# A change to a kernel

A Trainium2 kernel in raw Bass. Each change is traced through the code before it is run; then its result is given, and at the end why.

## The inputs

From the reference program:

~~~python
kernel_name = 'mk_gnn_resnorm_d4_gnn_r32_3d069d'
~~~

The reference program's inputs, by name, type and shape:

~~~text
x: float32 [3125, 96]
src: int32 [103125]
dst: int32 [103125]
edge_type_8: int32 [103125]
L0_gnn_gamma: float32 [11]
L1_gnn_qW: float32 [96, 96]
L1_gnn_kW: float32 [96, 96]
L1_gnn_vW: float32 [96, 96]
L2_gnn_weights: float32 [2, 8, 8, 12, 12]
L2_gnn_loop_w: float32 [2, 96, 96]
L2_gnn_bias: float32 [2, 96]
L3_gnn_W0: float32 [2, 96, 96]
L3_gnn_b0: float32 [2, 96]
L3_gnn_W1: float32 [2, 96, 96]
L3_gnn_b1: float32 [2, 96]
L3_gnn_W2: float32 [2, 192, 96]
L3_gnn_b2: float32 [2, 96]
~~~

## The kernel

This version passes the check below. Parts that the changes do not touch are left out, as marked.

~~~python
import math
from contextlib import ExitStack
import concourse.bass as bass
from concourse import mybir
F32 = mybir.dt.float32
F16 = mybir.dt.float16
BF16 = mybir.dt.bfloat16
I32 = mybir.dt.int32
U16 = mybir.dt.uint16
I16 = mybir.dt.int16
ALU = mybir.AluOpType
ACT = mybir.ActivationFunctionType
AX_X = mybir.AxisListType.X
P = 128
N = 3125
D = 96
NT = -(-N // P)
NP = NT * P
LAST = N - (NT - 1) * P
E = 103125
GCH = 13
NCH = -(-E // (P * GCH)) * GCH
HP = P // 2
NHALF = 2 * NCH
GROW = NCH // GCH
QROW = NHALF // GCH
STEPS = 10
DW = 16
WPT = P // DW
NW = NP // DW
SW = DW // 2
WPS = P // SW
NWS = NP // SW
WC = NT * SW
GRP = 3
PAIR = 2 * GRP
NCHP = -(-NCH // GRP) * GRP
DQ = 2 * DW
NQ = P // DQ
H = 4
# ... lines 41 to 52 left out
TD = NT - GT
# ... lines 54 to 58 left out
class Chain:
    def __init__(self, eng, sem):
        self.eng, self.sem, self.n = eng, sem, 0
    def __call__(self, ins):
        self.n += 1
        ins.then_inc(self.sem, 1)
        self.eng.wait_ge(self.sem, self.n)
        return self.n
def gnn_kernel(nc, a, out):
    with ExitStack() as top:
        def new_sb(ctx):
            return lambda name, shape, dt: ctx.enter_context(nc.sbuf_tensor(name, shape, dt))
        in_use = []
        def sem(name):
            in_use.append(nc.alloc_semaphore(name=name))
            return in_use[-1]
# ... lines 75 to 78 left out
        sb = new_sb(top)
        c_dram = nc.dram_tensor("c_dram", [NT, P, NP], F16, kind="Internal").ap()
        ct_dram = nc.dram_tensor("ct_dram", [NT, P, NP], F16, kind="Internal").ap()
        code_dram = nc.dram_tensor("code_dram", [NT, P, NQ, NT, DQ], U16, kind="Internal").ap()
# ... lines 83 to 88 left out
        rdeg = sb("rdeg", [P, NT], F32)
# ... lines 90 to 94 left out
        wqk = sb("wqk", [P, 2 * D], F32)
# ... lines 96 to 102 left out
        ct = ct_ctx.enter_context(nc.sbuf_tensor("ct", [P, NT, NT, P], F16))
        l0_ctx = ExitStack()
        sb = new_sb(l0_ctx)
        gam = sb("gam", [P, STEPS + 1], F32)
        dinv = sb("dinv", [P, NT], F32)
        gi = sb("gi", [NT, 2], I32)
        onehots = sb("onehots", [P, max(2 * PAIR * (P + WC), NT * 2 * D + 4 * D)], F16)
        u = [onehots[:, 0:NT * 2 * D].rearrange("p (t k d) -> p t k d", k=2, d=D)]
        power = sb("xpower", [P, 1], F32)
        scale = sb("xscale", [P, 2], F32)
        xall = sb("xall", [P, 1], F32)
# ... lines 114 to 128 stand in the diff
        deg = wqk[:, 89:89 + NT]
        identh = wqk[:, 0:64].bitcast(F16)
        with ExitStack() as ph:
            sb = new_sb(ph)
            s_in = sem("setup_in")
            s_pool = sem("setup_pool")
            s_dve = sem("setup_dve")
            s_pe = sem("setup_pe")
            s_tab = sem("setup_tab")
            words = lambda t, n: ct[0:QROW, t:t + 2, :, :].rearrange("p a s d -> p (a s d)").bitcast(F32)[:, 0:n]
            dst_cm = words(4, GCH * HP).bitcast(I32).rearrange("r (c p) -> r c p", p=HP)
            src_em, dst_em, typ_em = (ct[:, t:t + 1, :, :].rearrange("p a s d -> p (a s d)").bitcast(I32)[:, 0:NCH] for t in (6, 7, 8))
            place = ct[:, 0:2, :, :].rearrange("p a s d -> p (a s d)").bitcast(F32)[:, 0:2 * NCH].rearrange("p (k c) -> p k c", k=2)
            cmm = sb("cmm", [QROW, GCH, 2], F32)
            lent = onehots[:].bitcast(F32)
# ... lines 144 to 150 stand in the diff
            mc, mi = by_tile[:, 32:32 + WPS + 1], by_tile[:, 64:64 + WPS + 1].bitcast(I32)
            low = by_tile[:, 96:96 + WPS]
            assert 2 * WPS <= 32
            s_edge = sem("setup_edge")
# ... lines 155 to 161 stand in the diff
                    e.dma_start(dst_em[:], a["dst_em"]).then_inc(s_dst, 16)
                    e.dma_start(src_em[:], a["src_em"]).then_inc(s_src, 16)
                    e.dma_start(typ_em, a["typ_em"]).then_inc(s_typ, 16)
                    e.dma_start(dst_cm, a["dst_cm"].rearrange("r c p -> (r c p)").rearrange("(q c p) -> q c p", c=GCH, p=HP)).then_inc(s_in, 16)
                    e.wait_ge(s_in, 16)
                    e.dma_start(x[:], a["x_pt"]).then_inc(s_x_in, 16)
                    e.dma_start(gam[:], a["gamma"].partition_broadcast(P)).then_inc(s_x_in, 16)
# ... lines 169 to 185 stand in the diff
                    c(e.iota(starts, [[SW, NWS]], base=0, channel_multiplier=0, allow_small_or_imprecise_dtypes=True))
                    c(e.iota(cfwd[:], [[1, GCH]], base=1, channel_multiplier=GCH, allow_small_or_imprecise_dtypes=True))
                    c(e.iota(cbwd[:], [[-1, GCH]], base=NHALF, channel_multiplier=-GCH, allow_small_or_imprecise_dtypes=True))
                    c(e.memset(edge_col[:, NCH:NCHP], -1.0e6))
# ... lines 190 to 198 stand in the diff
                    c(e.tensor_copy(identh[:], ident[:]))
                    c(e.memset(padrow[:], 1.0))
                    c(e.affine_select(out=padrow[:], in_=padrow[:], compare_op=ALU.is_ge, fill=0.0,
                                      base=-N, pattern=[[P, NT]], channel_multiplier=1))
                @block.vector
                def _(e):
# ... lines 205 to 208 left out
                    c(e.tensor_scalar(place[:, 1, :], dst_em[:], float(WC - SW), None, ALU.mult))
# ... lines 210 to 217 left out
                    e.tensor_scalar(edge_sv[:, 0:NCH, 1].bitcast(I16), typ_em, float(1 << 11), float(15 << 10), ALU.mult, ALU.add).then_inc(s_edge, 1)
# ... lines 219 to 224 left out
                    def reached(k, bound, compare, weight):
                        for at in range(GCH):
                            ins = e.tensor_scalar(hits[:, k, at, :], starts, bound[:, at:at + 1], weight[:, at:at + 1],
# ... lines 228 to 268 left out
                    e.tensor_copy(mi[:, 0:WPS], mc[:, 0:WPS]).then_inc(s_tab, 1)
# ... lines 270 to 273 left out
                def _(e):
                    e.wait_ge(s_pool, IDENT)
                    for k in range(2):
                        e.wait_ge(s_dve, FIRST_HALF[k])
                        for w in range(WPS):
                            mm = e.transpose(turned[:, k, w, 0:QROW], best[:, k, :, w], ident[0:QROW, 0:QROW])
                        mm.then_inc(s_pe, 1)
# ... lines 281 to 284 left out
        def load_relations(e, of, s_load):
# ... lines 286 to 291 left out
            e.dma_start(bd[D:D + 1, 0, HW2:], a["bias"][of:of + 1, :]).then_inc(s_load, 16)
        LOADS = 2 * NB + 2
        def load(e, ap, least, most):
            return nc.values_load(ap, engines=[e.engine], min_val=least, max_val=most,
                                  skip_runtime_bounds_check_because="the tables hold tiles and chunks that exist")
        ROUND = 7
# ... lines 298 to 304 stand in the diff
            s_code = sem("cnt_code")
            s_one = sem("cnt_one")
            s_hot = sem("cnt_hot")
            s_used = sem("cnt_used")
            s_full = sem("cnt_full")
            s_out = sem("cnt_out")
            s_turn = sem("cnt_turn")
            s_turn_out = sem("cnt_turn_out")
            s_row_out = sem("cnt_row_out")
            s_ct_out = sem("cnt_ct_out")
            s_stored = [sem(f"cnt_stored{k}") for k in range(2)]
            s_zero = sem("cnt_zero")
            s_prep, s_xt, s_xone, s_xall, s_xread, s_gtab, s_gtab_in = (
# ... lines 318 to 325 stand in the diff
            words = [flat[:, a:b] for a, b in ((0, NP // 2), (NP // 2, NP // 2 + NT * DQ), (NP // 2 + NT * DQ, NP))]
            srchot = twos(words[2].bitcast(F16)[:, 0:2 * PAIR * P])
            hot = twos(onehots[:, 2 * PAIR * P:2 * PAIR * (P + WC)])
            chunk_of = lambda v, k, j: v[:, k, j // 2, :, j % 2]
            zero = onehots[:, NT * 2 * D:NT * 2 * D + P]
            crow = words[0].bitcast(F16)
            stage = words[1].bitcast(U16).rearrange("p (k s d) -> p k s d", k=2, s=NT)
            counts = ph.enter_context(nc.psum_tensor("counts", [P, RING, 512], F32))
            codes = ph.enter_context(nc.psum_tensor("codes", [P, RING, 512], F32))
            turn = [ph.enter_context(nc.psum_tensor(f"turn{k}", [P, ROUND + 1, P], F16)) for k in range(2)]
            def groups_of(e, t):
                return load(e, tile_tab[0:1, bass.ds(t, 1), WPS], 1, NCHP // GRP)
            def three(e, name):
                regs = [e.alloc_register(f"cnt_{name}_{k}") for k in ("done", "past", "free")]
                for r in regs:
# ... lines 341 to 373 stand in the diff
                    e.memset(zero, 0.0).then_inc(s_zero, 1)
                    e.wait_ge(s_xt, 1)
                    e.tensor_reduce(xone[:], counts[0:1, 2, 0:P], AX_X, ALU.max).then_inc(s_xone, 1)
                    n, past, free = three(e, "dve")
                    every = lambda v, m: v.unsqueeze(1).to_broadcast([P, GRP, m, 2])
                    each = lambda v, m: v.rearrange("p (g c) -> p g c", c=2).unsqueeze(2).to_broadcast([P, GRP, m, 2])
                    def tile(t):
                        groups = groups_of(e, t)
                        for w in range(WPT):
                            k = w % 2
                            e.reg_mov(free, past)
                            e.reg_mov(past, n)
# ... lines 386 to 395 stand in the diff
                                                ALU.mult).then_inc(s_code, 1)
                                e.reg_add(n, n, 1)
                                e.reg_mov(free, n)
                    def degrees(i):
                        ts = PARTS[i]
                        e.wait_ge(s_turn_out, NR * ts.stop + 2)
                        c(e.tensor_reduce(deg[:, ts], dacc[:, ts, :], AX_X, ALU.add))
                        c(e.tensor_scalar(dinv[:, ts], deg[:, ts], 1.0, None, ALU.max))
                        c(e.tensor_scalar(some[:, ts], deg[:, ts], 1.0, None, ALU.min))
                        e.reciprocal(rdeg[:, ts], dinv[:, ts]).then_inc(s_sq, 1)
                    def rows_scaled(i):
                        ts = PARTS[i]
                        e.wait_ge(s_sqo, i + 1)
# ... lines 409 to 422 left out
                    e.wait_ge(s_used, e.snap(n) + 1)
# ... lines 424 to 441 left out
                def _(e):
                    e.sem_inc(s_used, 1)
# ... lines 444 to 446 left out
                    def window(t, w, groups, first):
                        b, k = w % RING, w % 2
                        before = max(v for v in range(w - WPT, w) if v % WPT % RING == b)
                        if first and w == 2:
                            e.wait_ge(s_xread, 1)
                        if not first or before >= 0:
                            e.wait_ge(s_out, t * WPT + (before + 1))
                        for bank in (codes, counts):
                            e.matmul(bank[:, b, 0:2], zero, zero[:, 0:2], start=True, stop=False, skip_group_check=True)
                        with e.Fori(0, groups):
                            e.wait_ge(s_hot, e.snap(n) + 1)
# ... lines 458 to 461 left out
                            e.wait_ge(s_code, e.snap(n) + 2)
# ... lines 463 to 468 left out
                        e.matmul(codes[:, b, 0:2], zero, zero[:, 0:2], start=False, stop=True, skip_group_check=True).then_inc(s_full, 1)
                    def turn_round(t, q):
                        e.wait_ge(s_turn_out, t * NR + (q + 1))
                        if q == 0:
                            e.wait_ge(s_out, t * WPT + WPT)
                        for s in range(*rounds[q]):
                            mm = e.transpose(turn[q % 2][:, s - rounds[q][0], :],
                                             ct[:, bass.ds(t, 1), s, :].rearrange("p o d -> p (o d)"), identh[:])
                        mm.then_inc(s_turn, 1)
                    def tile(t, first):
                        groups = groups_of(e, t)
                        for w in range(WPT):
                            window(t, w, groups, first)
                            if not first and w in turned_after:
                                turn_round(t - 1, turned_after[w])
# ... lines 484 to 490 stand in the diff
                    for q in range(NR):
                        turn_round(NT - 1, q)
                @block.scalar
                def _(e):
                    e.wait_ge(s_xall, 1)
                    e.activation(xall[:], codes[:, 2, 0:1], ACT.Copy).then_inc(s_xread, 1)
                    def window_out(t, w, first):
                        q, h = w // 2, w % 2
                        if h == 0 and (q >= 2 or not first):
                            e.wait_ge(s_stored[q % 2], t * 32 + q // 2 * 16)
                        e.wait_ge(s_full, t * WPT + (w + 1))
                        sums = lambda bank: bank[:, w % RING, 0:2 * WC].rearrange("p (h s d) -> p h s d", h=2, d=SW)
                        e.activation(ct[:, bass.ds(t, 1), :, w * DW:(w + 1) * DW].rearrange("p o s (h d) -> p h (o s) d", h=2),
                                     sums(counts), ACT.Copy)
                        e.activation(stage[:, q % 2, :, h * DW:(h + 1) * DW].rearrange("p s (h d) -> p h s d", h=2),
                                     sums(codes), ACT.Copy).then_inc(s_out, 1)
                    def row_out(t, q, first):
                        if q == 0 and not first:
                            e.wait_ge(s_row_out, t * 16)
                        e.wait_ge(s_turn, t * NR + (q + 1))
# ... lines 511 to 533 stand in the diff
                        if q == 0:
                            root(1)
# ... lines 536 to 556 stand in the diff
        edge_ctx.close()
        def bcast(v, n=D):
            return v.unsqueeze(2).to_broadcast([P, NT, n])
        def fill_and_load(e_block, name, dest, s_one, clear, load, more=None):
            @e_block.gpsimd
            def _(e):
                for k, tensor in enumerate(clear):
                    e.memset(tensor, 0.0).then_inc(s_one, 1)
                    e.wait_ge(s_one, k + 1)
                e.memset(dest[D:D + 1, :], 1.0).then_inc(s_one, 1)
                e.wait_ge(s_one, len(clear) + 1)
                if more:
                    more(e)
            s_load = sem(name + "_load")
            @e_block.sync
            def _(e):
                if clear:
                    e.wait_ge(s_one, len(clear))
                loads = load(e, s_load)
                if loads:
                    e.wait_ge(s_load, 16 * loads)
        def norm_and_turn_phase(name, dest, clear, load, more=None):
            G = NT // 5
            tiles = lambda g: slice(5 * g, 5 * g + 5)
            with ExitStack() as ph:
# ... lines 582 to 585 left out
                s_dve, s_mean, s_sq, s_var, s_std, s_x, s_mm, s_out, s_one = (
                    sem(f"{name}_{k}") for k in ("dve", "mean", "sq", "var", "std", "x", "mm", "out", "one"))
                with nc.Block() as block:
                    fill_and_load(block, name, dest, s_one, clear, load, more)
                    @block.vector
                    def _(e):
                        c = Chain(e, s_dve)
                        for i in range(G + 2):
# ... lines 594 to 596 left out
                            if 0 <= i - 1 < G:
                                g = i - 1
                                e.wait_ge(s_sq, 5 * g + 5)
# ... lines 600 to 609 left out
                    def _(e):
                        for i in range(G + 3):
                            if i < G:
                                e.wait_ge(s_mean, i + 1)
                                for t in range(5 * i, 5 * i + 5):
                                    if t:
                                        e.wait_ge(s_sq, t)
                                    e.activation(sq[:], x[:, t, :], ACT.Square, bias=st[:, 0, t:t + 1],
                                                 accum_out=st[:, 1, t:t + 1]).then_inc(s_sq, 1)
                            if 0 <= i - 1 < G:
                                g = i - 1
                                e.wait_ge(s_var, g + 1)
                                e.activation(st[:, 2, tiles(g)], st[:, 1, tiles(g)], ACT.Sqrt).then_inc(s_std, 1)
                            if i >= 3:
                                g = i - 3
                                e.wait_ge(s_mm, g + 1)
                                e.activation(dest[0:D, 5 * g * P:(5 * g + 5) * P],
                                             banks[g % 3][0:D, 0:5, :].rearrange("p a b -> p (a b)"), ACT.Copy).then_inc(s_out, 1)
                    @block.tensor
                    def _(e):
                        for g in range(G):
                            e.wait_ge(s_x, 5 * g + 5)
                            if g >= 3:
                                e.wait_ge(s_out, g - 2)
                            for o in range(5):
                                mm = e.transpose(banks[g % 3][0:D, o, :], x[:, 5 * g + o, :], ident[:])
                            mm.then_inc(s_mm, 1)
        with ExitStack() as ph:
# ... lines 638 to 656 left out
            s_code = [sem(f"l0_code{k}") for k in range(2)]
            s_odd, s_fold, s_read, s_any = (sem("l0_" + k) for k in ("odd", "fold", "read", "any"))
            s_mean, s_nsq, s_var, s_std, s_dn, s_xn, s_mm, s_out = (
# ... lines 660 to 669 left out
            with nc.Block() as block:
                @block.sync
                def _(e):
                    e.wait_ge(s_row_out, 16 * NT)
                    e.wait_ge(s_ct_out, 16 * NT)
                    for k in range(2):
                        e.wait_ge(s_stored[k], 32 * NT)
                    e.wait_ge(s_gtab_in, 16)
                    def load_code(t, c, read_before):
                        if read_before is not None:
                            e.wait_ge(s_read, read_before)
                        e.dma_start(code[:, c % 2, :].bitcast(U16), code_dram[bass.ds(t, 1), :, :, :, :].rearrange("o p q s d -> (o p) (q s d)")
                                    ).then_inc(s_code[c % 2], 16)
# ... lines 683 to 694 left out
                def _(e):
                    e.memset(wmax[:], 0.0).then_inc(s_pre, 1)
                    e.wait_ge(s_wmax, 2)
                    e.partition_all_reduce(wtop[:], wmax[:], P, bass.bass_isa.ReduceOp.max).then_inc(s_wtop, 1)
                    e.wait_ge(s_wtop, 1)
                @block.tensor
                def _(e):
                    e.sem_inc(s_u, NT)
                    e.sem_inc(s_free, RS)
                    def turn(g):
                        e.wait_ge(s_xn, 5 * g + 5)
                        if g:
                            e.wait_ge(s_out, g)
# ... lines 708 to 731 left out
                def _(e):
# ... lines 733 to 739 left out
                    def digits(c, k, before):
                        if k == 0:
                            e.wait_ge(s_code[c % 2], before * 8 + 16 * (c // 2 + 1))
                            e.wait_ge(s_read, before + (c + 1))
                            e.scalar_tensor_tensor(code[:, c % 2, :], code[:, c % 2, :], 1, code[:, c % 2, :],
                                                   ALU.logical_shift_right, ALU.bitwise_and).then_inc(s_odd, 1)
                        else:
                            e.wait_ge(s_odd, before + (c + 1))
                            front, back = code[:, c % 2, 0:NP // 4], code[:, c % 2, NP // 4:]
                            e.tensor_tensor(front, front, back, ALU.bitwise_or).then_inc(s_fold, 1)
                            e.wait_ge(s_fold, before + (c + 1))
# ... lines 751 to 835 left out
                def _(e):
                    def tile(n, t, par):
                        e.wait_ge(s_s, n + 1)
                        e.activation(u[1 - par][:, t, 0, :], S[:, (par + t) % 2, :], ACT.Copy,
                                     scale=rdeg[:, t:t + 1]).then_inc(s_hi, 1)
# ... lines 841 to 877 left out
        def transpose_phase(name, source, dest, clear, load, relu=False):
            with ExitStack() as ph:
                s_mm, s_out, s_one = sem(name + "_mm"), sem(name + "_out"), sem(name + "_one")
                banks = [ph.enter_context(nc.psum_tensor(f"{name}_bank{k}", [P, 4, P], F32)) for k in range(4)]
                groups = [(g, min(NT, g + 4)) for g in range(0, NT, 4)]
# ... lines 883 to 885 left out
                    def _(e):
                        for n, (g0, g1) in enumerate(groups):
                            if n >= 4:
                                e.wait_ge(s_out, n - 3)
                            for t in range(g0, g1):
                                mm = e.transpose(banks[n % 4][0:D, t - g0, :], source[:, t, :], ident[:])
                            mm.then_inc(s_mm, 1)
                    @block.vector
                    def _(e):
                        for n, (g0, g1) in enumerate(groups):
                            e.wait_ge(s_mm, n + 1)
                            turned = banks[n % 4][0:D, 0:g1 - g0, :].rearrange("p a b -> p (a b)")
                            if relu:
                                e.tensor_scalar(dest[0:D, g0 * P:g1 * P], turned, 0.0, None, ALU.max).then_inc(s_out, 1)
                            else:
                                e.tensor_copy(dest[0:D, g0 * P:g1 * P], turned).then_inc(s_out, 1)
        rel_ctx = ExitStack()
        sb = new_sb(rel_ctx)
# ... lines 904 to 952 left out
                    def _(e):
                        e.memset(v[:, :, :, DH:DH + 1], 1.0).then_inc(s_z, 1)
                        e.memset(v[:, :, :, DH + 1:], 0.0).then_inc(s_z, 1)
                        e.wait_ge(s_z, 2)
                        e.memset(bmost[:], 0.0).then_inc(s_z, 1)
                        e.wait_ge(s_z, 3)
                    @block.sync
                    def _(e):
                        e.dma_start(vw[:], a["vW"]).then_inc(s_vw, 16)
                        for j in range(CR):
                            load_counts(e, 0, j)
                        store_piece(e, 0)
                        load_copies(e, 0)
                        store_piece(e, 1)
                        load_copies(e, 1)
                        store_piece(e, 2)
# ... lines 969 to 984 left out
                    def _(e):
                        for b in range(NQB):
                            for k in (1, 0):
                                n = 2 * b + 1 - k
                                e.wait_ge(s_qk, n + 1)
                                e.activation(high[k][:, b * QB:(b + 1) * QB], banks[n % RB][0:D, 0:QB], ACT.Copy,
                                             scale=scale[0:D, k:k + 1]).then_inc(s_hi, 1)
# ... lines 992 to 1039 left out
                    def _(e):
                        load_copies(e, 2)
                        for j in range(CR, NT):
                            e.wait_ge(s_pr, j - CR + 1 + UR)
                            load_counts(e, 0, j)
                        with e.Fori(1, NQB) as b:
                            for j in range(NT):
                                e.wait_ge(s_pr, b * NT + (j - CR + 1 + UR))
                                load_counts(e, b, j)
# ... lines 1049 to 1148 left out
        with ExitStack() as ph:
# ... lines 1150 to 1153 left out
            ones = sb("ones", [2, P], F32)
# ... lines 1155 to 1164 left out
            base = sb("base", [P, NT], F32)
# ... lines 1166 to 1200 left out
            for layer in range(2):
# ... lines 1202 to 1251 left out
                if layer == 0:
                    with ExitStack() as ph:
# ... lines 1254 to 1256 left out
                        rec = sb("rec", [P, 5, H], F32)
                        res = spare[:, 4 * (HW2 + D):4 * (HW2 + D) + 10 * D].bitcast(F32).rearrange("p (t d) -> p t d", d=D)
                        bank = ph.enter_context(nc.psum_tensor("ln1_bank", [P, 8, 512], F32))
                        table = [bank[:, 2 * k:2 * k + 2, :] for k in range(3)]
# ... lines 1261 to 1265 left out
                        s_att, s_read, s_mean, s_sq, s_var, s_std, s_x, s_one = (
                            sem("ln1_" + k) for k in ("att", "read", "mean", "sq", "var", "std", "x", "one"))
                        with nc.Block() as block:
                            @block.sync
                            def _(e):
                                load_edges(e)
                                for t in range(SLOTS):
                                    load_code(e, t)
                                for t in range(NT):
                                    e.wait_ge(s_lo, t + 1)
                                    store_table(e, t)
                            @block.gpsimd
                            def _(e):
                                e.memset(most[:], 0.0).then_inc(s_one, 1)
                                e.wait_ge(s_one, 1)
                                e.memset(ones[:], 1.0).then_inc(s_one, 1)
                                e.wait_ge(s_one, 2)
                                e.wait_ge(s_x, NT)
                                constants(e)
# ... lines 1285 to 1386 left out
                            def _(e):
# ... lines 1388 to 1394 left out
                                def root(g):
                                    e.wait_ge(s_var, g + 1)
                                    e.activation(st[:, 2, tiles(g)], st[:, 1, tiles(g)], ACT.Sqrt).then_inc(s_std, 1)
# ... lines 1398 to 1424 left out
                else:
                    with ExitStack() as tb:
                        bank = tb.enter_context(nc.psum_tensor("ht1_bank", [P, 8, 512], F32))
                        table = [bank[:, 2 * k:2 * k + 2, :] for k in range(3)]
# ... lines 1429 to 1432 left out
                            def _(e):
                                for t in range(SLOTS):
                                    load_code(e, t)
                                for t in range(NT):
                                    e.wait_ge(s_lo, t + 1)
                                    store_table(e, t)
                            @block.gpsimd
                            def _(e):
                                s_xadd = sem(nm + "xadd")
                                for g in range(G):
                                    e.wait_ge(s_hi, 5 * g + 5)
                                    e.tensor_tensor(x[:, tiles(g), :], x[:, tiles(g), :], hn[:, tiles(g), :], ALU.add).then_inc(s_xadd, 1)
                                    e.wait_ge(s_xadd, g + 1)
# ... lines 1446 to 1485 left out
                            def _(e):
                                for g in range(G):
                                    e.wait_ge(s_turn, g + 1)
                                    e.activation(ht[0:D, 5 * g * P:(5 * g + 5) * P], turned[g % 2][0:D, :], ACT.Relu).then_inc(s_ht, 1)
                                e.wait_ge(s_sc, 1)
                                for t in range(NT):
                                    high_out(e, table[t % 3], t)
                with ExitStack() as ga:
                    s_free, s_acc = (sem(nm + k) for k in ("free", "acc"))
# ... lines 1495 to 1497 left out
                    EARLY = 4
# ... lines 1499 to 1501 left out
                    bank = ga.enter_context(nc.psum_tensor(nm + "bank", [P, 8, 512], F32))
# ... lines 1503 to 1507 left out
                    GROUPS = [(g, k) for g in range(GT) for k in range(SLOTS)]
                    due = [min(len(GROUPS), math.floor((t + 1) * len(GROUPS) / TD - 0.5)) for t in range(TD)] + [len(GROUPS)]
# ... lines 1510 to 1516 left out
                    def chunk_at(e, first, group):
                        return nc.s_assert_within(e.snap(first + group * GG), 0, NCHG - GG,
                                                  skip_runtime_bounds_check_because="the table's first chunk leaves room for all groups")
# ... lines 1520 to 1523 left out
                    with nc.Block() as block:
                        @block.sync
                        def _(e):
                            if layer == 0:
                                load_relations(e, 1, s_load)
                            for t in range(SLOTS, TD):
                                e.wait_ge(s_mask, (t - SLOTS + 1) * R)
                                load_code(e, t)
                        @block.gpsimd
                        def _(e):
# ... lines 1534 to 1556 left out
                            for g in range(GT):
                                first = first_chunk(e, g)
# ... lines 1559 to 1567 left out
                        def _(e):
# ... lines 1569 to 1586 left out
                            def group(g, k):
                                late, since = g // EARLY, g % EARLY
# ... lines 1589 to 1626 left out
                        def _(e):
# ... lines 1628 to 1646 left out
                            past = [counter(e, f"dve_past{k}", 0) for k in range(2)]
# ... lines 1648 to 1652 left out
                            def rest_added(b):
                                for t in range(5 * b, min(TD, 5 * b + 5)):
                                    ins = e.scalar_tensor_tensor(goal[:, t, :], rest[:, b, (t % 5) * D:(t % 5 + 1) * D], rds[:, t:t + 1],
                                                                 goal[:, t, :], ALU.mult, ALU.add)
                                ins.then_inc(s_rest, 1)
                            def one_hots(g, first, at, k, n):
# ... lines 1659 to 1661 left out
                                for j in range(GG):
                                    ins = e.tensor_scalar(goh[:, k, j, :], lane[:], grel[:, k, j:j + 1], 2.0 ** -14,
                                                          ALU.is_equal, ALU.mult)
                                ins.then_inc(s_goh[k], 1)
                            def group(g, k):
                                first = first_chunk(e, g)
# ... lines 1668 to 1710 left out
        ct = ct_ctx.enter_context(nc.sbuf_tensor("ct_again", [P, NT, NT, P], F16))
        with ExitStack() as ph:
# ... lines 1713 to 1745 left out
            GROUPS = [(0, 5), (5, 10), (10, 15), (15, 20), (20, 23), (23, 25)]
# ... lines 1747 to 1750 left out
            with ExitStack() as blk:
                ubank = [blk.enter_context(nc.psum_tensor(nm + f"u{k}", [P, 512], F32)) for k in range(G)]
                sums = [blk.enter_context(nc.psum_tensor(nm + f"sums{k}", [P, 512], F32)) for k in range(RS)]
                rows = [b[:, 0:5 * D].rearrange("p (t d) -> p t d", d=D) for b in ubank]
# ... lines 1755 to 1761 left out
                s_mean, s_sq, s_var, s_std, s_x = (sem("ln2_" + k) for k in ("mean", "sq", "var", "std", "x"))
# ... lines 1763 to 1770 left out
                with nc.Block() as block:
# ... lines 1772 to 1788 left out
                    def _(e):
                        e.memset(b2, 0.0).then_inc(s_one, 1)
                        e.wait_ge(s_one, 1)
                        e.memset(ones3[:], 1.0).then_inc(s_one, 1)
# ... lines 1793 to 1897 left out
                    def _(e):
# ... lines 1899 to 1939 left out
                        def tile(layer, t):
                            e.wait_ge(s_sum[layer], t + 1)
                            c(e.tensor_reduce(S3[:, t % 2, :], sums[t % RS][:, 0:2 * D].rearrange("p (k d) -> p d k", k=2),
                                              AX_X, ALU.add))
                            e.scalar_tensor_tensor(y[:, t, :], S3[:, t % 2, :], scale[:, 1:2], sums[t % RS][:, 2 * D:3 * D],
                                                   ALU.mult, ALU.add).then_inc(s_y[layer], 1)
                        def step(layer, g, k):
# ... lines 1947 to 1969 left out
                            if k == 4 and layer == 1:
                                e.wait_ge(s_std2, g + 1)
                                c(e.reciprocal(stat[:, 3, ts], stat[:, 2, ts]))
                                for t in range(t0, t1):
                                    ins = e.tensor_scalar(x[:, t, :], x[:, t, :], stat[:, 0, t:t + 1], stat[:, 3, t:t + 1],
# ... lines 1975 to 2023 left out
                        def root(s_from, s_to, g, t0, t1):
                            e.wait_ge(s_from, g + 1)
                            e.activation(stat[:, 2, t0:t1], stat[:, 1, t0:t1], ACT.Sqrt).then_inc(s_to, 1)
# ... lines 2027 to 2127 left out
~~~

## The check

Each version is built for the chip and then run in the instruction-level simulator with its race detector on. The run must end, and the outputs must be finite and agree with the reference within bounds. A version can fail by a data race, a semaphore race, a deadlock, NaN or inf, wrong values, a read of memory that it has not written, or a refusal by the build. The simulator fills memory that was never written with NaN and refuses most reads of bytes that still belong to an earlier tile.

## Change 1, to the kernel above

~~~diff
--- before.py
+++ after.py
@@ -114,15 +114,16 @@
         edge_ctx = ExitStack()
         sb = new_sb(edge_ctx)
         tile_tab = sb("tile_tab", [1, NT, WPS + 1], I32)
-        iota = sb("iota", [P, WC, 2], F16)
+        iota = sb("iota", [P, GRP, WC, 2], F16)
         edges = sb("edges", [P, 4 * NCHP], F32)
-        edge_col = edges[:, 0:2 * NCHP]
-        edge_sv = edges[:, 2 * NCHP:].bitcast(F16).rearrange("p (c k) -> p c k", k=2)
+        edge_rec = edges[:].rearrange("p (c k) -> p c k", k=2)
+        edge_col = edge_rec[:, :, 1]
+        edge_sv = edges[:].bitcast(F16).rearrange("p (c k) -> p c k", k=4)[:, :, 0:2]
         val = edges[:, 0:NT * D].rearrange("p (t d) -> p t d", d=D)
-        woff = onehots[:, 2 * PAIR * (P + WC):2 * PAIR * (P + WC) + 2 * NWS].bitcast(F32)
-        assert 2 * PAIR * (P + WC) + 2 * NWS <= NT * 2 * D
+        woff = onehots[:, 2 * PAIR * (P + WC):2 * PAIR * (P + WC) + 2 * NW].bitcast(F32)
+        assert 2 * PAIR * (P + WC) + 2 * NW <= NT * 2 * D
         gc = sb("gc", [NT, 2], F32)
-        ones = sb("ones_row", [1, P], F32)
+        ones = onehots[0:1, NT * 2 * D + P:NT * 2 * D + 3 * P].bitcast(F32)
         xpart = sb("xpart", [P, 6], F32)
         xone = sb("xone", [1, 1], F32)
         some = wqk[:, 64:64 + NT]
@@ -144,7 +145,7 @@
             starts = onehots[0:QROW, 0:NWS]
             best = lent[0:QROW, NWS // 2:NWS // 2 + 2 * NWS].rearrange("q (k t w) -> q k t w", k=2, w=WPS)
             cfwd = sb("cfwd", [QROW, GCH], F32)
-            cbwd = sb("cbwd", [QROW, GCH], F32)
+            cbwd = ct[0:QROW, 14, :, :].rearrange("p s d -> p (s d)").bitcast(F32)[:, 0:GCH]
             hits = ct[0:QROW, 9:13, :, :].rearrange("p a s d -> p (a s d)")[:, 0:2 * GCH * NWS].rearrange("p (k c w) -> p k c w", k=2, w=NWS)
             by_tile = ct[0:NT, 13, :, :].rearrange("p s d -> p (s d)").bitcast(F32)
             mb = by_tile[:, 0:2 * WPS].rearrange("p (k w) -> p k w", k=2)
@@ -155,7 +156,7 @@
             s_shift = sem("setup_shift")
             s_x_in, s_dst, s_src, s_typ = (sem("setup_" + k) for k in ("x_in", "dst", "src", "typ"))
             turned = ph.enter_context(nc.psum_tensor("setup_turned", [NT, 2, WPS, P], F32))
-            MARGINS, IDENT, FIRST_HALF = 7, 12, [0, 0]
+            MARGINS, IDENT, FIRST_HALF = 7, 14, [0, 0]
             with nc.Block() as block:
                 @block.sync
                 def _(e):
@@ -169,17 +170,15 @@
                     e.wait_ge(s_edge, 1)
                     e.wait_ge(s_pool, MARGINS)
                     late = NCHP + NCH
-                    e.dma_start(edge_col[0:HP, NCHP:late], edge_col[HP:P, 0:NCH]).then_inc(s_shift, 16)
-                    e.dma_start(edge_col[HP:P, NCHP:late - 1], edge_col[0:HP, 1:NCH]).then_inc(s_shift, 16)
-                    e.dma_start(edge_sv[0:HP, NCHP:late, :].rearrange("p c k -> p (c k)"),
-                                edge_sv[HP:P, 0:NCH, :].rearrange("p c k -> p (c k)")).then_inc(s_shift, 16)
-                    e.dma_start(edge_sv[HP:P, NCHP:late - 1, :].rearrange("p c k -> p (c k)"),
-                                edge_sv[0:HP, 1:NCH, :].rearrange("p c k -> p (c k)")).then_inc(s_shift, 16)
+                    e.dma_start(edge_rec[0:HP, NCHP:late, :].rearrange("p c k -> p (c k)"),
+                                edge_rec[HP:P, 0:NCH, :].rearrange("p c k -> p (c k)")).then_inc(s_shift, 16)
+                    e.dma_start(edge_rec[HP:P, NCHP:late - 1, :].rearrange("p c k -> p (c k)"),
+                                edge_rec[0:HP, 1:NCH, :].rearrange("p c k -> p (c k)")).then_inc(s_shift, 16)
                     e.wait_ge(s_tab, 1)
                     e.dma_start(tile_tab[:], mi[:, :]).then_inc(s_in, 16)
                     e.wait_ge(s_in, 32)
                     e.wait_ge(s_x_in, 32)
-                    e.wait_ge(s_shift, 64)
+                    e.wait_ge(s_shift, 32)
                 @block.gpsimd
                 def _(e):
                     c = Chain(e, s_pool)
@@ -190,9 +189,11 @@
                     c(e.memset(edge_col[:, NCHP + NCH - 1:], -1.0e6))
                     c(e.memset(edge_sv[:, NCH:NCHP, :], 0.0))
                     c(e.memset(edge_sv[:, NCHP + NCH - 1:, :], 0.0))
-                    c(e.iota(iota[:], [[1, WC], [0, 2]], base=0, channel_multiplier=0, allow_small_or_imprecise_dtypes=True))
-                    c(e.iota(woff, [[-WC, NWS]], base=0, channel_multiplier=0, allow_small_or_imprecise_dtypes=True))
-                    c(e.memset(ones[:], 1.0))
+                    c(e.iota(iota[:, 0, :, :], [[1, WC], [0, 2]], base=-WC, channel_multiplier=0, allow_small_or_imprecise_dtypes=True))
+                    c(e.iota(iota[:, 1, :, :], [[1, WC], [WC, 2]], base=-WC, channel_multiplier=0, allow_small_or_imprecise_dtypes=True))
+                    c(e.iota(iota[:, 2, :, :], [[1, WC], [0, 2]], base=0, channel_multiplier=0, allow_small_or_imprecise_dtypes=True))
+                    c(e.iota(woff, [[-2 * WC, NW]], base=-WC, channel_multiplier=0, allow_small_or_imprecise_dtypes=True))
+                    c(e.memset(ones, 1.0))
                     c(e.memset(ident[:], 0.0))
                     c(e.affine_select(out=ident[:], in_=ident[:], compare_op=ALU.not_equal, fill=1.0,
                                       base=0, pattern=[[-1, P]], channel_multiplier=1))
@@ -298,7 +299,10 @@
         rounds = [(q, min(NT, q + ROUND)) for q in range(0, NT, ROUND)]
         assert WC <= 256 and len(rounds) == NR and 2 * WC <= 512 and 2 * NR == WPT and WPS == 2 * WPT
         RING = 3
-        turned_after = {1: 0, 3: 1, 4: 2, 6: 3}
+        turned_after = {1: 0, 3: 1, 4: 2, 5: 3}
+        RECS = 4
+        LAG = 5
+        assert WPT % RECS == 0
         with ExitStack() as ph:
             sb = new_sb(ph)
             s_sel = sem("cnt_sel")
@@ -318,8 +322,12 @@
                 sem("cnt_" + k) for k in ("prep", "xt", "xone", "xall", "xread", "gtab", "gtab_in"))
             PARTS = [slice(0, NT - 2), slice(NT - 2, NT - 1), slice(NT - 1, NT)]
             s_sq, s_sqo = sem("l0_sqrt_in"), sem("l0_sqrt_out")
-            sel = wqk[:, 114:114 + 2 * PAIR].bitcast(F16).rearrange("p (k c g) -> p k c g", k=2, c=2)
-            col = wqk[:, 134:134 + PAIR].bitcast(BF16).rearrange("p (k g) -> p k g", k=2)
+            rec = wqk[:, 114:114 + RECS * 2 * PAIR].rearrange("p (k g c) -> p k g c", k=RECS, c=2)
+            rec_sv = wqk[:, 114:114 + RECS * 2 * PAIR].bitcast(F16).rearrange("p (k g c) -> p k g c", k=RECS, c=4)
+            sel = wqk[:, 162:162 + 2 * PAIR].bitcast(F16).rearrange("p (k c g) -> p k c g", k=2, c=2)
+            col = wqk[:, 174:174 + PAIR].bitcast(BF16).rearrange("p (k g) -> p k g", k=2)
+            assert 114 + RECS * 2 * PAIR <= 162
+            s_rec = [sem(f"cnt_rec{k}") for k in range(RECS)]
             s_col = sem("cnt_col")
             twos = lambda v: v.rearrange("p (k g s c) -> p k g s c", k=2, g=GRP, c=2)
             codehot = twos(onehots[:, 0:2 * PAIR * P])
@@ -341,33 +349,6 @@
                     e.reg_mov(r, 0)
                 return regs
             with nc.Block() as block:
-                @block.gpsimd
-                def _(e):
-                    e.sem_inc(s_code, 1)
-                    n, past, free = three(e, "pool")
-                    with e.Fori(0, NT) as t:
-                        groups = groups_of(e, t)
-                        for w in range(WPT):
-                            e.reg_mov(free, past)
-                            e.reg_mov(past, n)
-                            with e.Fori(0, groups) as g:
-                                chunks = []
-                                for h in range(2):
-                                    first = load(e, tile_tab[0:1, bass.ds(t, 1), 2 * w + h], 0, 2 * NCHP - GRP)
-                                    chunks.append(nc.s_assert_within(
-                                        e.snap(g * GRP + first), 0, 2 * NCHP - GRP,
-                                        skip_runtime_bounds_check_because="the table's first chunk leaves room for all groups"))
-                                e.wait_ge(s_code, e.snap(free) + 1)
-                                for h in range(2):
-                                    ins = e.tensor_copy(sel[:, w % 2, :, h * GRP:(h + 1) * GRP],
-                                                        edge_sv[:, bass.ds(chunks[h], GRP), :].rearrange("p g c -> p c g"))
-                                ins.then_inc(s_sel, 1)
-                                for h in range(2):
-                                    ins = e.tensor_tensor(col[:, w % 2, h * GRP:(h + 1) * GRP], edge_col[:, bass.ds(chunks[h], GRP)],
-                                                          woff[:, bass.ds(t * WPS + (2 * w + h), 1)].to_broadcast([P, GRP]), ALU.add)
-                                ins.then_inc(s_col, 1)
-                                e.reg_add(n, n, 1)
-                                e.reg_mov(free, n)
                 @block.vector
                 def _(e):
                     c = Chain(e, s_prep)
@@ -386,10 +367,10 @@
                             with e.Fori(0, groups):
                                 e.wait_ge(s_used, e.snap(free) + 1)
                                 e.wait_ge(s_sel, e.snap(n) + 1)
-                                e.tensor_tensor(srchot[:, k, :, :, :], every(iota[:, 0:P, :], P), each(sel[:, k, 0, :], P),
+                                e.tensor_tensor(srchot[:, k, :, :, :], every(iota[:, 2, 0:P, :], P), each(sel[:, k, 0, :], P),
                                                 ALU.is_equal).then_inc(s_one, 1)
-                                e.wait_ge(s_col, e.snap(n) + 1)
-                                e.tensor_tensor(hot[:, k, :, :, :], every(iota[:], WC), each(col[:, k, :], WC),
+                                e.wait_ge(s_col, e.snap(n) + 2)
+                                e.tensor_tensor(hot[:, k, :, :, :], iota[:], each(col[:, k, :], WC),
                                                 ALU.is_equal).then_inc(s_hot, 1)
                                 e.wait_ge(s_one, e.snap(n) + 1)
                                 e.tensor_tensor(codehot[:, k, :, :, :], srchot[:, k, :, :, :], each(sel[:, k, 1, :], P),
@@ -484,7 +465,7 @@
                     e.sem_inc(s_turn_out, 2)
                     e.transpose(counts[0:1, 2, 0:P], xpart[:, 5:6], ident[:]).then_inc(s_xt, 1)
                     e.wait_ge(s_xone, 1)
-                    e.matmul(codes[:, 2, 0:1], ones[:], xone[:], start=True, stop=True).then_inc(s_xall, 1)
+                    e.matmul(codes[:, 2, 0:1], ones, xone[:], start=True, stop=True).then_inc(s_xall, 1)
                     tile(0, True)
                     with e.Fori(1, NT) as t:
                         tile(t, False)
@@ -511,23 +492,45 @@
                         a0, a1 = rounds[q]
                         e.activation(crow[:, a0 * P:a1 * P], turn[q % 2][:, 0:a1 - a0, :].rearrange("p s d -> p (s d)"),
                                      ACT.Copy, accum_out=dacc[:, bass.ds(t, 1), q]).then_inc(s_turn_out, 1)
-                    def tile(t, first, second):
+                    e.sem_inc(s_code, 1)
+                    n, past, free = three(e, "act")
+                    taken = [e.alloc_register(f"cnt_act_taken{k}") for k in range(RECS)]
+                    for r in taken:
+                        e.reg_mov(r, 0)
+                    def chosen(t, w, groups):
+                        e.reg_mov(free, past)
+                        e.reg_mov(past, n)
+                        with e.Fori(0, groups):
+                            e.wait_ge(s_rec[w % RECS], e.snap(taken[w % RECS]) * 32 + 32)
+                            e.wait_ge(s_code, e.snap(free) + 1)
+                            e.activation(sel[:, w % 2, :, :], rec_sv[:, w % RECS, :, 0:2].rearrange("p g c -> p c g"),
+                                         ACT.Copy).then_inc(s_sel, 1)
+                            e.activation(col[:, w % 2, :], rec[:, w % RECS, :, 1], ACT.Identity,
+                                         bias=woff[:, bass.ds(t * WPT + w, 1)]).then_inc(s_col, 1)
+                            e.reg_add(taken[w % RECS], taken[w % RECS], 1)
+                            e.reg_add(n, n, 1)
+                            e.reg_mov(free, n)
+                    def tile(t, first, second, last=False):
+                        groups = groups_of(e, t)
                         for w in range(WPT):
-                            if w:
-                                window_out(t, w - 1, first)
+                            chosen(t, w, groups)
+                            if w >= 2:
+                                window_out(t, w - 2, first)
                             elif not first:
-                                window_out(t - 1, WPT - 1, second)
-                            if not first and w - 1 in turned_after:
-                                row_out(t - 1, turned_after[w - 1], second)
+                                window_out(t - 1, WPT - 2 + w, second)
+                            if not first and w - 2 in turned_after:
+                                row_out(t - 1, turned_after[w - 2], second)
+                            if last and w == 2:
+                                root(0)
+                    def root(i):
+                        e.wait_ge(s_sq, i + 1)
+                        e.activation(dinv[:, PARTS[i]], rdeg[:, PARTS[i]], ACT.Sqrt).then_inc(s_sqo, 1)
                     tile(0, True, False)
                     tile(1, False, True)
                     with e.Fori(2, NT - 1) as t:
                         tile(t, False, False)
-                    def root(i):
-                        e.wait_ge(s_sq, i + 1)
-                        e.activation(dinv[:, PARTS[i]], rdeg[:, PARTS[i]], ACT.Sqrt).then_inc(s_sqo, 1)
-                    root(0)
-                    tile(NT - 1, False, False)
+                    tile(NT - 1, False, False, True)
+                    window_out(NT - 1, WPT - 2, False)
                     window_out(NT - 1, WPT - 1, False)
                     for q in range(NR):
                         row_out(NT - 1, q, False)
@@ -536,21 +539,62 @@
                     root(2)
                 @block.sync
                 def _(e):
-                    def tile(t, first):
-                        for q in range(NQ):
-                            if q == NQ - 1 and not first:
-                                row(t - 1)
-                            e.wait_ge(s_out, t * WPT + 2 * (q + 1))
-                            e.dma_start(code_dram[bass.ds(t, 1), :, q, :, :].rearrange("o p s d -> (o p) (s d)"),
-                                        stage[:, q % 2, :, :].rearrange("p s d -> p (s d)")).then_inc(s_stored[q % 2], 16)
+                    e.sem_inc(s_col, 1)
+                    n = e.alloc_register("cnt_sp_done")
+                    e.reg_mov(n, 0)
+                    past = [e.alloc_register(f"cnt_sp_past{k}") for k in range(RECS)]
+                    for r in past:
+                        e.reg_mov(r, 0)
+                    def records(t, w, groups):
+                        free = past[0]
+                        for k in range(RECS - 1):
+                            e.reg_mov(past[k], past[k + 1])
+                        e.reg_mov(past[RECS - 1], n)
+                        with e.Fori(0, groups) as g:
+                            chunks = []
+                            for h in range(2):
+                                first = load(e, tile_tab[0:1, bass.ds(t, 1), 2 * w + h], 0, 2 * NCHP - GRP)
+                                chunks.append(nc.s_assert_within(
+                                    e.snap(g * GRP + first), 0, 2 * NCHP - GRP,
+                                    skip_runtime_bounds_check_because="the table's first chunk leaves room for all groups"))
+                            e.wait_ge(s_col, e.snap(free) + 1)
+                            for h in range(2):
+                                e.dma_start(rec[:, w % RECS, h * GRP:(h + 1) * GRP, :].rearrange("p g c -> p (g c)"),
+                                            edge_rec[:, bass.ds(chunks[h], GRP), :].rearrange("p g c -> p (g c)")).then_inc(s_rec[w % RECS], 16)
+                            e.reg_add(n, n, 1)
+                            e.reg_mov(free, n)
+                    def quarter(t, q):
+                        e.wait_ge(s_out, t * WPT + 2 * (q + 1))
+                        e.dma_start(code_dram[bass.ds(t, 1), :, q, :, :].rearrange("o p s d -> (o p) (s d)"),
+                                    stage[:, q % 2, :, :].rearrange("p s d -> p (s d)")).then_inc(s_stored[q % 2], 16)
+                    def own(t):
                         e.dma_start(ct_dram[bass.ds(t, 1), :, :].rearrange("o p n -> (o p) n"),
                                     ct[:, bass.ds(t, 1), :, :].rearrange("p o s d -> p (o s d)")).then_inc(s_ct_out, 16)
                     def row(t):
                         e.wait_ge(s_turn_out, t * NR + (NR + 2))
                         e.dma_start(c_dram[bass.ds(t, 1), :, :].rearrange("o p n -> (o p) n"), crow).then_inc(s_row_out, 16)
-                    tile(0, True)
-                    with e.Fori(1, NT) as t:
-                        tile(t, False)
+                    def stored(t, w, before, rows):
+                        for q in range(NQ):
+                            due = 2 * q + 1 + LAG
+                            if due == w:
+                                quarter(t, q)
+                            elif due == w + WPT and before:
+                                quarter(t - 1, q)
+                                if q == NQ - 2 and rows:
+                                    row(t - 2)
+                                if q == NQ - 1:
+                                    own(t - 1)
+                    def tile(t, before, rows):
+                        groups = groups_of(e, t)
+                        for w in range(WPT):
+                            records(t, w, groups)
+                            stored(t, w, before, rows)
+                    tile(0, False, False)
+                    tile(1, True, False)
+                    with e.Fori(2, NT) as t:
+                        tile(t, True, True)
+                    for w in range(LAG):
+                        stored(NT, w, True, True)
                     row(NT - 1)
                     e.wait_ge(s_gtab, 1)
                     e.dma_start(gather_tab[:], gi[:, :]).then_inc(s_gtab_in, 16)
~~~

### Trace

1. Hunks in order.
 - Layout: `iota` becomes [P, 3, 200, 2]. `edges` becomes two-word records: word 0 holds the F16 pair and word 1 the column. `woff` shrinks to NW=200 entries, and `ones` moves into `onehots`.
 - `cbwd` moves into `ct` tile 14.
 - `IDENT` goes from 12 to 14.
 - Four shift DMAs become two, with a final wait of 32.
 - Three iotas and a new `woff` base.
 - `turned_after` has 5:3; `RECS=4`, `LAG=5`.
 - `rec`, `sel` and `col` in `wqk`; four `s_rec` semaphores.
 - The Pool counting block is removed; DVE operands and the `s_col` threshold change.
 - The PE `ones` operand changes.
 - ACT takes over selection, drains windows two late, and `root(0)` moves.
 - SP fetches records and stores later.

2. Numbers: NT=25, WPT=8, WPS=16, NW=200, WC=200, NCH=806, NCHP=807. `onehots` has max(3936, 5184)=5184 F16 columns. `woff` is 3936..4336, `zero` 4800..4928 and `ones` 4928..5184, which is 128 F32. These are disjoint, and the setup views `starts`/`best` end at 2000. `ones` is memset by Pool in the setup block. `cbwd` in tile 14 is clear of tiles 0–1, 4–8, 9–12 and 13 in the printed views.

3. Pool chain count: starts, cfwd and cbwd (3) plus four memsets give 7 = `MARGINS`. Three iotas, `woff` and `ones` give 12, and the `ident` memset and select give 14. `IDENT` agrees.

4. Is every record word written? Chunks 0..805 come from setup and 806 from margins. Chunks 807..1612 (lower partitions) and 807..1611 (upper) come from the shift DMAs, and 1612..1613 from margins. The two DMAs move both words, after the same `s_edge`/`MARGINS` waits that guarded the four, and 2·16=32 matches the new wait. The lines filling `edge_col` are left out; its name and indexing stay.

5. Do the columns still match? For window j, `woff[j] = -200 - 400j`. Half h=0 then falls in [-200,0) and h=1 in [0,200). Column slots 0–2 are h=0 and 3–5 are h=1; `each` pairs them (0,1),(2,3),(4,5). `iota[:,0]` is -200.. for both, `iota[:,1]` is -200.. then 0.., and `iota[:,2]` is 0.. for both. The pairing fits. BF16 holds integers to 256 exactly, and larger magnitudes round to at least 256, outside the range. `srchot` uses `iota[:,2,0:P]`, still 0..127.

6. `wqk` has 192 words: `some` 64..89, `deg` 89..114, `rec` 114..162, `sel` 162..174, `col` 174..180. `rec_sv` has 4·6·4=96 F16, equal to 48 words. No printed views collide. ACT reads SBUF and writes SBUF, and its bias is a [P,1] F32 operand; the Trainium skill gives scale and bias as [128,1] pointers. Whether the builder takes a register-held offset there is not shown.

7. Space: `iota` grows 1600 bytes, `ones_row` gives back 512 and `cbwd` 52. `ct` alone is 160000 bytes, but the other allocations are partly left out, so the total cannot be formed.

8. Reuse of `rec`. In `records`, after the shift, `past[0]` is the count of groups through window w-4. `wait_ge(s_col, free + 1)` with SP's own `sem_inc(s_col, 1)` therefore waits for the old slot's column read. The `sel` read precedes it on ACT, which the Trainium skill gives as strict FIFO. Inside a window `free` becomes n, so one group per slot is in flight. ACT waits `taken*32+32`, the full count of both DMAs. DVE's `n + 2` accounts for the extra one.

9. Reuse of `sel`/`col`: ACT's `free` is the count through w-2, and `s_code` starts at 1 from ACT's `sem_inc`. `s_code` is incremented by the last of DVE's three ops, so both reads are over. No DVE increment can precede that `sem_inc`, since DVE first needs `s_sel`. `val` and `u`, which alias `edges` and `woff`, are reused only downstream of DVE waits on `s_col`, as far as printed.

10. ACT/PE cycle? PE window (t,0) needs the drain of (t-1,6), and (t,1) needs (t-1,7). ACT runs those drains after `chosen(t,0)` and `chosen(t,1)`. With one group, `chosen` waits only for codes through w-2. With two, its second group waits for code 0, which DVE makes without PE starting the window. With three, ACT's third group needs code 1, DVE's group 1 needs PE to have used group 0, and PE needs the drain behind `chosen`: a cycle.

11. Can `groups` be 3? A half-window covers 8 nodes, on average 33·8=264 edges; the shifted copy starts chunks at 64-edge steps. Then 264+63=327 fits in GRP·128=384. Three groups would need over about 700 edges in one half-window. With roughly even destinations that does not occur; the edge draw itself is not shown. Two groups are rare and safe.

12. Turn rounds: PE turn 2 (after window 4) needs row 0 out, done at ACT w=3. Turn 3 (after window 5) needs row 1, at ACT w=5 after `chosen(5)`, which needs codes only through window 3 and its own first. Row 3 goes out at w=7. No cycle.

13. SP stores: quarter 0 at (t,6), quarters 1, 2, 3 at (t+1, 0/2/4). Quarter q waits for the drain of window 2q+1, done at ACT step 2q+3, whose records are already issued by SP step 2q+6. ACT's drain (t,0) at step 2 needs quarter (t-1,2), issued at SP step 2; (t,2) at step 4 needs (t-1,3), SP step 4; (t,4) at 6 needs (t,0), SP 6; (t,6) at (t+1,0) needs (t,1), SP (t+1,0). In each, SP needs only earlier drains.

14. Rows: `row(t-2)` at SP (t,2) needs four row-outs of t-2, finished at ACT (t-1,7). ACT `row_out(t-1,0)` at (t,3) needs that store. Tiles 1 and 2 agree with `second` and `rows`. The tail loop w=0..4 at NT stores quarters 1–3 of tile 24, row 23 and own(24); `row(NT-1)` follows. All totals reach 32·NT and 16·NT.

15. `root(0)` at tile 24, w=2: it needs `degrees(0)`, i.e. row-outs through tile 22, complete at ACT (23,7). The older order forces `degrees(0)` before DVE's tile 24. If `rows_scaled(0)` also stood before that tile, ACT's `chosen(24,2)` would wait on DVE in a cycle; the call lines are left out, so this stays open.

16. Weighing: no printed line gives a certain failure. The riskiest new access is the DMA into `rec`, closed by `e.wait_ge(s_col, e.snap(free) + 1)`. The remaining risks are the register-held `bias` offset, three groups, the unseen DVE order and the space total. The forecast is a pass.

Verdict before the run: it passes the check (chance of passing: 77 in 100).

### Result

The version passed the check.

## Why change 1 passed

A near version deadlocked:

~~~text
DeadlockException: Deadlock detected!
simulate(): machine quiescent with 18 timeline(s) still parked — deadlock:
  Core 0: SP waits for ACT, ACT waits for SP.
  The program has branches, so an instruction said to be still to come may never run.
  Core 0: SP is stuck at I-27311 (FusedRegOps, just before kernel.py:558): cnt_col (Sem138) is 2 and must be >= 3. ACT I-1818 (Activation, kernel.py:508) would add 1, but comes 9 instructions after I-1795, where ACT is stuck; 6 more instructions would add to it.
  Core 0: ACT is stuck at I-1795 (EventSemaphore, just before kernel.py:484): cnt_stored1 (Sem123) is 0 and must be >= 752. SP I-2448 (DMACopy, kernel.py:564) would add 16, but 
~~~

From that version to this one:

~~~diff
--- before.py
+++ after.py
@@ -507,5 +507,5 @@
                                          ACT.Copy).then_inc(s_sel, 1)
                             e.activation(col[:, w % 2, :], rec[:, w % RECS, :, 1], ACT.Identity,
-                                         bias=woff[:, 0:1]).then_inc(s_col, 1)
+                                         bias=woff[:, bass.ds(t * WPT + w, 1)]).then_inc(s_col, 1)
                             e.reg_add(taken[w % RECS], taken[w % RECS], 1)
                             e.reg_add(n, n, 1)
@@ -526,4 +526,8 @@
                         e.wait_ge(s_sq, i + 1)
                         e.activation(dinv[:, PARTS[i]], rdeg[:, PARTS[i]], ACT.Sqrt).then_inc(s_sqo, 1)
+                    tile(0, True, False)
+                    tile(1, False, True)
+                    with e.Fori(2, NT - 1) as t:
+                        tile(t, False, False)
                     tile(NT - 1, False, False, True)
                     window_out(NT - 1, WPT - 2, False)
~~~

ACT now both refills the selection and drains the banks, while SP both fetches records and stores quarters, so the two engines wait on each other in both directions. It holds because ACT runs every tile, in SP's order: `tile(0, True, False)`, `tile(1, False, True)`, the loop `e.Fori(2, NT - 1)`, then `tile(NT - 1, False, False, True)`. SP may be at most a few windows ahead through `e.wait_ge(s_col, e.snap(free) + 1)`. ACT's drain of window (t,6) waits for quarter (t,1), which SP issues at (t+1,0), after drains already made.

The near version lacks ACT's first three calls, so ACT begins at tile 24. There `window_out(t - 1, WPT - 2 + w, second)` with w=0 is window (23,6). Its wait is 23·32 + 3//2·16 = 752 on `cnt_stored1`, the message's number, and the count is 0. `cnt_col` is 2: one from SP's `sem_inc` and likely one from `chosen(24, 0)`. SP needs 3 before it can fetch on, and the next column read lies behind ACT's stuck wait. SP's window is not named; with one group per window it is likely window 5 of tile 0.

The rule comes from the code and the message: the tile numbers in the thresholds require every tile to be run. The `bias` line adds no wait; the near version stopped before its values could be compared.

On a chip. No chip run of this version is shown, and a pass in the simulator leaves that open.

The trace in hindsight. The forecast was right. Step 13 decided it, with steps 8 and 14: its "(t,6) at (t+1,0) needs (t,1)" is the very wait, 752 for t=23, where the near version stopped. The pass settles for this run the open doubts of step 6 (the builder takes a register-held `bias` offset), step 7 (the space fits) and step 15 (`rows_scaled(0)` does not block ACT before `root(0)`). Step 15 rested on left-out call lines, and step 11 on a guess that destinations are roughly even. The three-group cycle of step 10 still stands in the passing version for other inputs; it was not run.

To carry over. When an engine that drains buffers also takes over feeding the pipeline, list for each tile which store each drain waits for and which feed each fetch waits for, and check that both engines run every tile their semaphore thresholds count.
